# A change to a kernel

A Trainium2 kernel in Tile for eight cores. Each change is traced through the code before it is run; then its result is given, and at the end why.

## The inputs

From the reference program:

~~~python
kernel_name = 'mk_vit_tower_d1_tok_img1024_r4_765c38'
~~~

The reference program's inputs, by name, type and shape, before any split over the cores:

~~~text
x: bfloat16 [16, 3, 96, 96]
L0_tok_W: bfloat16 [256, 768]
L0_tok_b: bfloat16 [256]
L0_tok_class_token: bfloat16 [1, 1, 256]
L0_tok_pos_embedding: bfloat16 [1, 37, 256]
L0_attn_Wq: bfloat16 [256, 1024]
L0_attn_bq: bfloat16 [1024]
L0_attn_Wk: bfloat16 [256, 1024]
L0_attn_bk: bfloat16 [1024]
L0_attn_Wv: bfloat16 [256, 1024]
L0_attn_bv: bfloat16 [1024]
L0_attn_Wo: bfloat16 [1024, 256]
L0_attn_bo: bfloat16 [256]
L0_ffn_router_w: bfloat16 [256, 8]
L0_ffn_router_b: bfloat16 [8]
L0_ffn_w1: bfloat16 [8, 256, 1024]
L0_ffn_b1: bfloat16 [8, 1024]
L0_ffn_w2: bfloat16 [8, 1024, 256]
L0_ffn_b2: bfloat16 [8, 256]
~~~

## The kernel

This version passes the check below.

~~~python
import numpy as np
import ml_dtypes
import concourse.bass as bass
from concourse import mybir
from concourse.masks import make_identity
BF = mybir.dt.bfloat16
F32 = mybir.dt.float32
AF = mybir.ActivationFunctionType
ALU = mybir.AluOpType
AX = mybir.AxisListType
ET = mybir.EngineType
ALL = ("core_a", "core_b", "hbm")
GROUPS = [list(range(8))]
T = 74
N = 37
CAP = 93
BIG = 512.0
C_SEL, C_TRI, C_IOTA, C_NI = 0, 128, 202, 298
C_END = 384
def input_shard_spec():
    return {
        "x": (ALL, None, None, None),
        "L0_ffn_w1": (ALL, None, None),
        "L0_ffn_b1": (ALL, None),
        "L0_ffn_w2": (ALL, None, None),
        "L0_ffn_b2": (ALL, None),
    }
def _consts():
    c = np.zeros((128, C_END), np.float32)
    for n in range(T):
        i = n % N
        c[i, C_SEL + n] = 1.0
        c[37 if i == 0 else 38, C_SEL + n] = 1.0
    a = np.arange(T)
    c[:T, C_TRI:C_TRI + T] = (a[:, None] < a[None, :]) - BIG * np.eye(T)
    c[:, C_IOTA:C_IOTA + CAP] = np.arange(CAP)[None, :]
    for j in range(N):
        c[j, C_NI + j] = -1.0
        c[64 + j, C_NI + N + j] = -1.0
    return c.astype(ml_dtypes.bfloat16)
def kernel(tc, ins, outs):
    nc = tc.nc
    ins = {k: v[tuple(slice(None) for _ in v.shape)] for k, v in ins.items()}
    out = outs[0][:, :, :]
    consts = nc.inline_tensor(_consts(), name="cst")
    with (
        tc.sbuf_pool(name="sb", bufs=1) as sb,
        tc.psum_pool(name="pp", bufs=1) as pp,
        nc.allow_low_precision(reason="bf16 operands"),
        tc.manual_schedule(engines={ET.PE, ET.Activation, ET.DVE}),
    ):
        _body(tc, nc, ins, out, consts, sb, pp)
def _body(tc, nc, ins, out, consts, sb, pp):
    starters = {}
    keep = []
    def st(shape, dt, name):
        return sb.tile(shape, dt, name=name)
    def bank(slot, name, shape=(128, 512), dt=F32):
        keep.append(pp.tile(list(shape), dt, name=name, tag=f"bank{slot}", bufs=1))
        return keep[-1]
    def mm(o, lhsT, rhs, key):
        p0 = o.base_partition()
        q = tuple(range(p0 // 32, (p0 + o.shape[0] - 1) // 32 + 1))
        d = starters.setdefault(id(key), {})
        first = [x for x in q if x in d]
        assert len(first) in (0, len(q))
        nc.tensor.matmul(o, lhsT, rhs, start=not first, stop=True, skip_group_check=True)
        for x in q:
            d[x] = True
    xs = st([72, 768], BF, "xs")
    xr = st([72, 6, 128], BF, "xr")
    wn = st([128, 2, 768], BF, "wn")
    cst = st([128, C_END], BF, "cst")
    pb = st([128, 256], BF, "pb")
    wq = st([128, 2, 1024], BF, "wq")
    wk = st([128, 2, 1024], BF, "wk")
    wv = st([128, 2, 1024], BF, "wv")
    wo = st([128, 8, 256], BF, "wo")
    w1 = st([128, 2, 1024], BF, "w1")
    w2 = st([128, 8, 256], BF, "w2")
    rw = st([128, 2, 8], BF, "rw")
    bk = st([128, 128], BF, "bk")
    bv = st([128, 1024], BF, "bv")
    bq = st([128, 1024], BF, "bq")
    b1 = st([128, 1024], BF, "b1")
    bs = st([128, 520], BF, "bs")
    bo, b2, rb = bs[:, 0:256], bs[:, 256:512], bs[:, 512:520]
    def kxm(nm):
        a = ins[nm] if "attn" in nm else ins[nm][0]
        return a.rearrange("(c p) d -> p c d", p=128)
    nc.scalar.preload_act_table_set("natural_log_exp_and_others")
    nc.vector.memset(pb[:], 0.0)
    nc.sync.dma_start(out=xs[:], in_=ins["x"].rearrange("b c (g p) w -> (b c g) (p w)", p=8))
    nc.scalar.dma_start(out=wn[:, 0], in_=ins["L0_tok_W"][0:128, :])
    nc.sync.dma_start(out=wn[:, 1], in_=ins["L0_tok_W"][128:256, :])
    nc.scalar.dma_start(out=cst[:], in_=consts[:, :])
    nc.scalar.dma_start(out=pb[38:39, :], in_=ins["L0_tok_b"].unsqueeze(0))
    identt = st([128, 128], BF, "ident")
    make_identity(nc, identt[:])
    nc.gpsimd.dma_start(out=pb[37:38, :], in_=ins["L0_tok_class_token"][0])
    ident = identt[:]
    sel = cst[:, C_SEL:C_SEL + T]
    tri = cst[0:T, C_TRI:C_TRI + T]
    iota = cst[:, C_IOTA:C_IOTA + CAP]
    negI = [cst[b * 64:b * 64 + N, C_NI + b * N:C_NI + b * N + N] for b in range(2)]
    ones = st([128, 256], BF, "ones")
    nc.vector.memset(ones[:], 1.0)
    epsc = st([128, 1], F32, "epsc")
    nc.vector.memset(epsc[:], 1e-5)
    pT = st([128, 6, T], BF, "pT")
    nc.vector.memset(pT[:].rearrange("p k (b t) -> p k b t", b=2)[:, :, :, 0:1], 0.0)
    xnT = st([128, 2, 128], BF, "xnT")
    nc.vector.memset(xnT[:, :, N:64], 0.0)
    nc.vector.memset(bv[:], 0.0)
    nc.vector.memset(bk[:], 0.0)
    nc.vector.memset(bq[:], 0.0)
    fours = st([128, 64], BF, "fours")
    nc.vector.memset(fours[:], BIG / 128)
    c256 = st([128, 128], BF, "c256")
    nc.vector.memset(c256[:], 1.0 / 256)
    nc.vector.memset(bs[:], 0.0)
    pid = nc.vector.partition_id()
    def half(w, nm, hf):
        nc.sync.dma_start(out=w[:, :, hf * 512:hf * 512 + 512], in_=kxm(nm)[:, :, hf * 512:hf * 512 + 512])
    half(wk, "L0_attn_Wk", 0)
    nc.sync.dma_start(out=pb[0:37, :], in_=ins["L0_tok_pos_embedding"][0])
    half(wq, "L0_attn_Wq", 0)
    nc.sync.dma_start(out=bv[0:1, :], in_=ins["L0_attn_bv"].unsqueeze(0))
    nc.sync.dma_start(out=bq[0:1, :], in_=ins["L0_attn_bq"].unsqueeze(0))
    half(wk, "L0_attn_Wk", 1)
    half(wq, "L0_attn_Wq", 1)
    half(wv, "L0_attn_Wv", 0)
    half(wv, "L0_attn_Wv", 1)
    for w, nm, n in ((wo, "L0_attn_Wo", 2), (w1, "L0_ffn_w1", 2), (w2, "L0_ffn_w2", 4)):
        k = w.shape[1] // n
        for j in range(n):
            nc.sync.dma_start(out=w[:, j * k:j * k + k], in_=kxm(nm)[:, j * k:j * k + k])
    nc.gpsimd.dma_start(out=rw[:], in_=ins["L0_ffn_router_w"].rearrange("(c p) d -> p c d", p=128))
    nc.gpsimd.dma_start(out=rb[0:1, :], in_=ins["L0_ffn_router_b"].unsqueeze(0))
    nc.gpsimd.dma_start(out=bo[0:1, :], in_=ins["L0_attn_bo"].unsqueeze(0))
    nc.gpsimd.dma_start(out=b2[0:1, :], in_=ins["L0_ffn_b2"])
    def warm(o, n, cols=256):
        for _ in range(n):
            nc.tensor.matmul(o[:, 0:cols], ones[:, 0:128], ones[:, 0:cols], start=True, stop=True, skip_group_check=True)
    hps = [pp.tile([128, 512], F32, name=f"h{q}", bufs=1) for q in range(2)]
    hx = [hps[q][0:T, 0:128] for q in range(2)]
    cols = [slice(0, 128), slice(128, 256)]
    warm(hps[0], 9)
    warm(hps[1], 1)
    xrv = xr[:].rearrange("r w (p q) -> r w p q", p=8)
    xv = xs[:].rearrange("r (p w q) -> r w p q", p=8, w=6)
    nc.scalar.copy(xrv[:, 4:6], xv[:, 4:6])
    nc.scalar.dma_start(out=bk[0:8, :], in_=ins["L0_attn_bk"].rearrange("(c p) -> c p", p=128))
    for k in range(2):
        nc.vector.tensor_copy(xrv[:, 2 * k:2 * k + 2], xv[:, 2 * k:2 * k + 2])
    wT = st([128, 6, 256], BF, "wT")
    wps = {}
    def wtrans(dh):
        for q in range(2):
            wps[dh, q] = bank(2 + dh * 2 + q, f"wp{dh}{q}", (128, 3, 128), BF)
        for kt in range(6):
            nc.tensor.transpose(wps[dh, kt // 3][:, kt % 3, :], wn[:, dh, kt * 128:kt * 128 + 128], ident)
    def wevac(dh, q, eng):
        eng(wT[:, 3 * q:3 * q + 3, cols[dh]], wps[dh, q][:])
    xT = [bank(q, f"xT{q}", (128, 3, 72), BF) for q in range(2)]
    for gw in range(6):
        nc.tensor.transpose(xT[gw // 3][:, gw % 3, :], xr[:, gw, :], ident[0:72, 0:72])
    for q in range(2):
        for b in range(2):
            for half in range(2):
                o = pT[:].rearrange("p (c hf) t -> p c hf t", hf=2)[:, :, half, b * N + 1:b * N + 37].rearrange("p c (g w) -> p c g w", w=6)[:, :, :, q * 3:q * 3 + 3]
                i = xT[q][:].rearrange("p w (b c g h) -> p b h c g w", b=2, c=3, h=2)[:, b, half]
                (nc.vector.tensor_copy, nc.scalar.copy)[q](o, i)
    wtrans(0)
    wevac(0, 0, nc.scalar.copy)
    wevac(0, 1, nc.vector.tensor_copy)
    wtrans(1)
    wevac(1, 0, nc.scalar.copy)
    wevac(1, 1, nc.vector.tensor_copy)
    nc.vector.memset(b1[:], 0.0)
    nc.gpsimd.dma_start(out=b1[0:1, :], in_=ins["L0_ffn_b1"])
    for q in range(2):
        for kt in range(6):
            mm(hx[q], pT[:, kt, :], wT[:, kt, cols[q]], hps[q])
        mm(hx[q], sel, pb[:, cols[q]], hps[q])
    def stats(tag, lv, stt=None):
        mv = st([T, 2], F32, "mv" + tag)
        rs = st([T, 1], F32, "rs" + tag)
        if stt is None:
            stt = st([T, 2, 6], F32, "stt" + tag)
            for q in range(2):
                nc.vector.bn_stats(stt[:, q], hx[q])
        nc.vector.bn_aggr(mv[:], stt[:])
        nc.scalar.activation(lv, mv[:, 1:2], AF.Ln, bias=epsc[0:T, :])
        nc.scalar.activation(rs[:], lv, AF.Exp, scale=-0.5)
        return mv, rs
    q_ps = [bank(2, "q0"), bank(4, "q1")]
    v_ps = [bank(3, "v0"), bank(5, "v1")]
    biasT = st([128, 24], F32, "biasT")
    rwf = st([128, 2, 8], F32, "rwf")
    rwc = st([128, 2, 2, 8], BF, "rwc")
    xm = st([T, 256], BF, "xm")
    xn = st([T, 256], BF, "xn")
    for hf in range(2):
        mm(v_ps[hf][0:101, :], ones[:, 0:101], bv[:, hf * 512:hf * 512 + 512], v_ps[hf])
    btb = bank(0, "btb")
    mm(btb[:, 0:8], bk[:], ident[:, 0:8], btb)
    for q in range(2):
        mm(btb[:, 8:16], c256[:], rw[:, q, :], btb)
    for hf in range(2):
        for c4 in range(4):
            c = hf * 4 + c4
            mm(q_ps[hf][:, c4 * T:c4 * T + T], bq[:, c * 128:c * 128 + 128], ones[:, 0:T], q_ps[hf])
    mm(btb[:, 16:24], ones[:, 0:128], rb, btb)
    warm(btb[:, 256:512], 3)
    mv, rs = stats("a", bank(1, "lva")[0:T, 0:1])
    nc.scalar.copy(biasT[:], btb[:, 0:24])
    for q in range(2):
        nc.vector.tensor_scalar(xm[:, cols[q]], hx[q], mv[:, 0:1], None, op0=ALU.subtract)
    hb = st([T, 256], BF, "hb")
    for q in range(2):
        nc.scalar.copy(hb[:, cols[q]], hx[q])
    for q in range(2):
        nc.vector.tensor_scalar(xn[:, cols[q]], xm[:, cols[q]], rs[:], None, op0=ALU.mult)
    xo = xnT[:].rearrange("p q (b t) -> p q b t", b=2)[:, :, :, 0:N]
    for q in range(2):
        tpq = bank(q, f"tp{q}", (128, T), BF)
        nc.tensor.transpose(tpq[:], xn[:, cols[q]], ident[0:T, 0:T])
        i = tpq[:].rearrange("p (b t) -> p b t", b=2)
        if q == 0:
            nc.scalar.copy(xo[:, q], i)
        else:
            nc.vector.tensor_copy(xo[:, q], i)
    HC = 4 * N
    qT = [st([128, 4 * T + 32], BF, f"qT{hf}") for hf in range(2)]
    for hf in range(2):
        nc.vector.memset(qT[hf][:, 4 * T:], 0.0)
    kT = [st([128, 4 * T], BF, f"kT{hf}") for hf in range(2)]
    v = st([128, 1024], BF, "v")
    aT = st([128, 8, T], BF, "aT")
    MW = (64, 37)
    pt = {}
    k_ps = [None, None]
    def qk(hf, which, lo=0, hi=4):
        w = (wq, wk)[which]
        if which == 1 and lo == 0:
            k_ps[hf] = bank(hf, f"k{hf}")
        ps = (q_ps, k_ps)[which][hf]
        for q in range(2):
            for c4 in range(lo, hi):
                c = hf * 4 + c4
                mm(ps[:, c4 * T:c4 * T + T], w[:, q, c * 128:c * 128 + 128], xo[:, q], ps)
        s = slice(hf * 4 + lo, hf * 4 + hi)
        sT = slice(lo * T, hi * T)
        i = ps[:, lo * T:hi * T]
        if which == 0:
            nc.scalar.copy(qT[hf][:, sT], i)
        else:
            nc.vector.tensor_tensor(kT[hf][:, sT].rearrange("p (c t) -> p c t", t=T), i.rearrange("p (c t) -> p c t", t=T), biasT[:, s].unsqueeze(2).to_broadcast([128, hi - lo, T]), op=ALU.add)
    def vmm(hf, eng):
        ps = v_ps[hf]
        s = slice(hf * 512, hf * 512 + 512)
        for q in range(2):
            mm(ps[0:101, :], xnT[:, q, 0:101], wv[:, q, s], ps)
        eng(v[0:101, s], ps[0:101, :])
    S_ps = {}
    def scores(hf):
        for par in range(2):
            S_ps[hf, par] = bank(((2, 0), (4, 1))[hf][par], f"s{hf}{par}")
        for which in range(2):
            for c4 in range(4):
                for b in range(2):
                    for par in range(2):
                        r0 = par * 64
                        g = b if which else b ^ par
                        l, r = (kT[hf], qT[hf]) if which else (qT[hf], kT[hf])
                        t0 = c4 * T + b * N
                        mm(S_ps[hf, par][g * 64:g * 64 + MW[g], which * 256 + c4 * N:which * 256 + c4 * N + N], l[r0:r0 + 64, t0:t0 + MW[g]], r[r0:r0 + 64, t0:t0 + N], S_ps[hf, par])
    ms = {}
    def rowmax(hf):
        for par in range(2):
            m = ms[hf, par] = st([128, 4], BF, f"m{hf}{par}")
            nc.vector.tensor_reduce(m[0:101, :], S_ps[hf, par][0:101, 0:HC].rearrange("p (c j) -> p c j", j=N), axis=AX.X, op=ALU.max)
    pt = {}
    def probs(hf):
        for c4 in range(4):
            for b in range(2):
                for par in range(2):
                    g = b ^ par
                    mm(S_ps[hf, par][b * 64:b * 64 + MW[b], 256 + c4 * N:256 + c4 * N + N], ms[hf, par][g * 64:g * 64 + N, c4:c4 + 1].to_broadcast([N, MW[b]]), negI[g], S_ps[hf, par])
        for par in range(2):
            p = pt[hf, par] = st([128, HC], BF, f"p{hf}{par}")
            nc.scalar.activation(p[0:101, :], S_ps[hf, par][0:101, 256:256 + HC], AF.Exp)
    o_ps = {}
    ld = {}
    rd = {}
    def values(hf):
        for b in range(2):
            o_ps[hf, b] = bank(((3, 2), (0, 5))[hf][b], f"o{hf}{b}")
        for par in range(2):
            for b in range(2):
                mm(o_ps[hf, b][par * 64:par * 64 + 64, 256:256 + HC], ones[b * 64:b * 64 + N, 0:64], pt[hf, par][b * 64:b * 64 + N, :], o_ps[hf, b])
        for c4 in range(4):
            for b in range(2):
                for par in range(2):
                    hd = (hf * 4 + c4) * 2 + par
                    mm(o_ps[hf, b][par * 64:par * 64 + 64, c4 * N:c4 * N + N], v[b * 64:b * 64 + N, hd * 64:hd * 64 + 64], pt[hf, par][b * 64:b * 64 + N, c4 * N:c4 * N + N], o_ps[hf, b])
        for b in range(2):
            ld[hf, b] = o_ps[hf, b][:, 256:256 + HC]
            nc.scalar.activation(ld[hf, b], o_ps[hf, b][:, 256:256 + HC], AF.Ln)
    def norm(hf):
        for b in range(2):
            rd[hf, b] = st([128, HC], F32, f"rd{hf}{b}")
            nc.scalar.activation(rd[hf, b][:], ld[hf, b], AF.Exp, scale=-1.0)
            nc.vector.tensor_tensor(aT[:, hf * 4:hf * 4 + 4, b * N:b * N + N], o_ps[hf, b][:, 0:HC].rearrange("p (c i) -> p c i", c=4), rd[hf, b][:].rearrange("p (c i) -> p c i", c=4), op=ALU.mult)
    qk(0, 1)
    qk(0, 0)
    qk(1, 1)
    qk(1, 0)
    scores(0)
    rowmax(0)
    vmm(0, nc.scalar.copy)
    scores(1)
    rowmax(1)
    probs(0)
    vmm(1, nc.vector.tensor_copy)
    probs(1)
    values(0)
    nc.vector.tensor_tensor(rwf[:], rw[:], biasT[:, 8:16].unsqueeze(1).to_broadcast([128, 2, 8]), op=ALU.subtract)
    nc.vector.tensor_copy(rwc[:, 0], rwf[:])
    nc.vector.tensor_tensor(rwc[:, 1], rwf[:], rwc[:, 0], op=ALU.subtract)
    norm(0)
    values(1)
    for q in range(2):
        mm(hx[q], ones[:, 0:T], bo[:, cols[q]], hps[q])
    hT_ps = bank(1, "hT_ps")
    hTq = [hT_ps[:, q * T:q * T + T] for q in range(2)]
    for q in range(2):
        mm(hTq[q], hb[:, cols[q]], ident[0:T, 0:T], hT_ps)
        mm(hTq[q], bo[:, cols[q]], ones[:, 0:T], hT_ps)
    def wo_rows(cs):
        for q in range(2):
            for c in cs:
                mm(hx[q], aT[:, c, :], wo[:, c, cols[q]], hps[q])
    def wo_cols(cs):
        for q in range(2):
            for c in cs:
                mm(hTq[q], wo[:, c, cols[q]], aT[:, c, :], hT_ps)
    wo_rows(range(4))
    wo_cols(range(3))
    norm(1)
    wo_rows(range(4, 8))
    wo_cols(range(3, 8))
    hbT = st([128, 2, T], BF, "hbT")
    xm2 = st([T, 256], BF, "xm2")
    stt = st([T, 2, 6], F32, "sttb")
    lg = bank(3, "lg")
    for q in range(2):
        nc.vector.bn_stats(stt[:, q], hx[q])
    nc.scalar.copy(hbT[:].rearrange("p q t -> p (q t)"), hT_ps[:, 0:2 * T])
    warm(bank(0, "wx"), 2)
    mv, rs = stats("b", bank(4, "lvb")[0:T, 0:1], stt)
    for q in range(2):
        nc.vector.tensor_scalar(xm2[:, cols[q]], hx[q], mv[:, 0:1], None, op0=ALU.subtract)
    for q in range(2):
        for k in range(2):
            mm(lg[0:T, 0:8], hbT[:, q, :], rwc[:, k, q, :], lg)
    lgt = st([T, 8], F32, "lgt")
    nc.vector.scalar_tensor_tensor(lgt[:], lg[0:T, 0:8], rs[:], biasT[0:T, 16:24], op0=ALU.mult, op1=ALU.add)
    xb = st([T, 256], BF, "xb")
    xc = [slice(0, 96), slice(96, 256)]
    for q in range(2):
        nc.scalar.activation(xb[:, xc[q]], xm2[:, xc[q]], AF.Copy, scale=rs[:])
    m8 = st([T, 8], F32, "m8")
    nc.vector.max(m8[:], lgt[:])
    mask = st([T, 8], BF, "mask")
    nc.vector.tensor_scalar(mask[:], lgt[:], m8[:, 1:2], None, op0=ALU.is_ge)
    xall = st([T, 8, 256], BF, "xall")
    mall = st([T, 8, 8], BF, "mall")
    nm = st([T, 1], F32, "nm")
    nc.vector.tensor_scalar(nm[:], m8[:, 0:1], -1.0, None, op0=ALU.mult)
    ge = st([T, 8], F32, "ge")
    gs = st([T, 1], F32, "gs")
    nc.scalar.activation(ge[:], lgt[:], AF.Exp, bias=nm[:], accum_out=gs[:])
    nc.scalar.preload_act_table(AF.Gelu)
    gr = st([T, 1], F32, "gr")
    nc.vector.reciprocal(gr[:], gs[:])
    gw = st([T, 8], F32, "gw")
    nc.vector.tensor_scalar(gw[:], ge[:], gr[:], None, op0=ALU.mult)
    keys = [bank(0, "key0"), bank(2, "key1")]
    kvs = [k[0:T, 0:32] for k in keys]
    fs = [bank(4, "f0"), bank(5, "f1")]
    def fbias(c):
        f = fs[c // 2]
        mm(f[:, (c % 2) * CAP:(c % 2) * CAP + CAP], b1[:, c * 128:c * 128 + 128], ones[:, 0:CAP], f)
    for c in range(4):
        fbias(c)
    for q in range(2):
        mm(kvs[q], ones[:, 0:T], fours[:, 0:32], keys[q])
    hres = st([T, 256], F32, "hres")
    for q in range(2):
        nc.scalar.copy(hres[:, cols[q]], hx[q])
    eo = [hps[q][0:CAP, 256:384] for q in range(2)]
    def eo_mm(q, lhsT, rhs):
        nc.tensor.matmul(eo[q], lhsT, rhs[:, cols[q]], start=False, stop=True, skip_group_check=True)
    warm(bank(1, "we"), 6)
    St = [st([T, 2, CAP], BF, f"S{k}") for k in range(4)]
    St[3:] = [st([T, 1, CAP], BF, f"S{k}") for k in (6, 7)]
    ke = st([T, 2], F32, "ke")
    kall = st([T, 64], F32, "kall")
    ko = st([T, 8], F32, "ko")
    k3 = [kv.rearrange("p (r e) -> p r e", e=8) for kv in kvs]
    def onehot(r, n):
        k = k3[r // 4][:, r % 4:r % 4 + n, bass.ds(pid, 1)]
        nc.vector.tensor_tensor(St[r // 2][:, 0:n, :], iota[0:T].unsqueeze(1).to_broadcast([T, n, CAP]), k.to_broadcast([T, n, CAP]), op=ALU.is_equal)
    NP = 4
    W = 256 // NP
    oall = [st([CAP, 8, W], BF, f"oall{k}") for k in range(NP)]
    fall = st([T, 8, 256], BF, "fall")
    with tc.collective(replica_groups=GROUPS, shared_outs=[mall[:], xall[:], fall[:]] + [o[:] for o in oall], sems=3 + NP) as cc:
        s0, s1, s2 = cc.sems[0:3]
        so = cc.sems[3:]
        cc.remote_dma_broadcast_einops(xall[:, :, xc[0]], xb[:, xc[0]], remote_sem=s1, repeat="R p f -> S p R f")
        cc.remote_dma_broadcast_einops(mall[:], mask[:], remote_sem=s0, repeat="R p f -> S p R f")
        cc.remote_dma_broadcast_einops(xall[:, :, xc[1]], xb[:, xc[1]], remote_sem=s1, repeat="R p f -> S p R f")
        cc.wait_inc(s0, 16, acquire=[mall[:]])
        mf = mall[:].rearrange("p r e -> p (r e)")
        for q in range(2):
            mm(kvs[q], tri, mf[:, 32 * q:32 * q + 32], keys[q])
            for d in range(1, 4 + 4 * q):
                lo = max(d, 4 * q)
                mm(keys[q][0:T, 8 * lo - 32 * q:32], ones[0:T, 0:T], mf[:, 8 * (lo - d):8 * (4 + 4 * q - d)], keys[q])
        onehot(0, 2)
        onehot(2, 2)
        nc.vector.tensor_copy(ke[:].unsqueeze(2), k3[1][:, 2:4, bass.ds(pid, 1)])
        nc.gpsimd.tensor_scalar(St[4][:, 0, :], iota[0:T, :], ke[:, 1:2], None, op0=ALU.is_equal)
        onehot(4, 2)
        onehot(6, 1)
        cc.wait_inc(s1, 32, acquire=[xall[:]])
        for q in range(2):
            nc.vector.tensor_copy(kall[:, 32 * q:32 * q + 32], kvs[q])
        nc.vector.tensor_copy(ko[:].unsqueeze(1), kall[:].rearrange("p (r e) -> p r e", e=8)[:, bass.ds(pid, 1), :])
        warm(bank(3, "wf"), 2)
        xg = [bank(3, "xg0"), bank(1, "xg1")]
        for r in range(8):
            for dc in range(2):
                mm(xg[dc][:, 0:CAP], xall[:, r, dc * 128:dc * 128 + 128], (St[4][:, 0, :] if r == 7 else St[r // 2][:, r % 2, :]), xg[dc])
        fs += [bank(0, "f2"), bank(2, "f3")]
        for c in range(4, 8):
            fbias(c)
        for q in range(2):
            eo_mm(q, ones[:, 0:CAP], b2)
        xgT = st([128, 2, CAP], BF, "xgT")
        nc.vector.tensor_copy(xgT[:, 0, :], xg[0][:, 0:CAP])
        nc.scalar.copy(xgT[:, 1, :], xg[1][:, 0:CAP])
        order = (0, 1, 2, 3)
        hT = st([128, 8, CAP], BF, "hT")
        for c2 in range(4):
            f = fs[c2]
            for j in range(2):
                c = c2 * 2 + j
                for q in range(2):
                    mm(f[:, j * CAP:j * CAP + CAP], w1[:, q, c * 128:c * 128 + 128], xgT[:, q, :], f)
            nc.scalar.activation(hT[:, c2 * 2:c2 * 2 + 2, :].rearrange("p c t -> p (c t)"), f[:, 0:2 * CAP], AF.Gelu)
        So = st([T, 8, CAP], BF, "So")
        for e in range(8):
            nc.vector.tensor_scalar(So[:, e, :], iota[0:T, :], ko[:, e:e + 1], gw[:, e:e + 1], op0=ALU.is_equal, op1=ALU.mult)
        sp = bank(4, "sot", (128, 8, T), BF)
        SoT = st([CAP, 8, T], BF, "SoT")
        seq = [(0, 0), (0, 1), (1, 0), (1, 1), (0, 2), (0, 3), (1, 2), (0, 4), (0, 5), (0, 6), (0, 7)]
        for q, c in seq + [(1, c) for c in range(3, 8)]:
            eo_mm(q, hT[:, c, :], w2[:, c, :])
        eb = st([CAP, 256], BF, "eb")
        for q in range(2):
            (nc.vector.tensor_copy, nc.scalar.copy)[q](eb[:, cols[q]], eo[q])
        for e in range(8):
            nc.tensor.transpose(sp[0:CAP, e, :], So[:, e, :], ident[0:T, 0:T])
        nc.vector.tensor_copy(SoT[:], sp[0:CAP])
        for n in range(NP):
            cc.remote_dma_broadcast_einops(oall[n][:], eb[:, n * W:n * W + W], remote_sem=so[n], repeat="R p f -> S p R f")
        for n in range(NP):
            cc.wait_inc(so[n], 16, acquire=[oall[n][:]])
        fo = [st([T, W], BF, f"fo{n}") for n in range(NP)]
        for n, k in enumerate(order):
            cb_ps = bank((0, 2, 3, 1)[n], f"cmb{n}")
            for e in range(8):
                mm(cb_ps[0:T, 0:W], SoT[:, e, :], oall[n][:, e, :], cb_ps)
            nc.vector.tensor_tensor(fo[n][:], cb_ps[0:T, 0:W], hres[:, k * W:k * W + W], op=ALU.add)
        for n, k in enumerate(order):
            cc.remote_dma_broadcast_einops(fall[:, :, k * W:k * W + W], fo[n][:], remote_sem=s2, repeat="R p f -> S p R f")
        cc.wait_inc(s2, 16 * NP, acquire=[fall[:]])
    nc.sync.dma_start(out=out.rearrange("b n d -> (b n) d").rearrange("(r p) d -> p r d", p=T), in_=fall[:])
~~~

## The check

Each version is built for the chip and then run in the instruction-level simulator with its race detector on. The run must end, and the outputs must be finite and agree with the reference within bounds. A version can fail by a data race, a semaphore race, a deadlock, NaN or inf, wrong values, a read of memory that it has not written, or a refusal by the build. The simulator fills memory that was never written with NaN and refuses most reads of bytes that still belong to an earlier tile. Tile gives a tile its slot at its first write; tiles of one tag take their slots in the order in which the code first writes them, while other ready work may be reordered; a deadlock over slots is found when the kernel is built.

## Change 1, to the kernel above

~~~diff
--- before.py
+++ after.py
@@ -47,7 +47,7 @@
         tc.sbuf_pool(name="sb", bufs=1) as sb,
         tc.psum_pool(name="pp", bufs=1) as pp,
         nc.allow_low_precision(reason="bf16 operands"),
-        tc.manual_schedule(engines={ET.PE, ET.Activation, ET.DVE}),
+        tc.manual_schedule(engines={ET.PE, ET.Activation, ET.DVE, ET.Pool}),
     ):
         _body(tc, nc, ins, out, consts, sb, pp)
 def _body(tc, nc, ins, out, consts, sb, pp):
@@ -125,8 +125,8 @@
     half(wk, "L0_attn_Wk", 0)
     nc.sync.dma_start(out=pb[0:37, :], in_=ins["L0_tok_pos_embedding"][0])
     half(wq, "L0_attn_Wq", 0)
-    nc.sync.dma_start(out=bv[0:1, :], in_=ins["L0_attn_bv"].unsqueeze(0))
-    nc.sync.dma_start(out=bq[0:1, :], in_=ins["L0_attn_bq"].unsqueeze(0))
+    nc.gpsimd.dma_start(out=bv[0:1, :], in_=ins["L0_attn_bv"].unsqueeze(0))
+    nc.gpsimd.dma_start(out=bq[0:1, :], in_=ins["L0_attn_bq"].unsqueeze(0))
     half(wk, "L0_attn_Wk", 1)
     half(wq, "L0_attn_Wq", 1)
     half(wv, "L0_attn_Wv", 0)
@@ -145,7 +145,7 @@
     hps = [pp.tile([128, 512], F32, name=f"h{q}", bufs=1) for q in range(2)]
     hx = [hps[q][0:T, 0:128] for q in range(2)]
     cols = [slice(0, 128), slice(128, 256)]
-    warm(hps[0], 9)
+    warm(hps[0], 8)
     warm(hps[1], 1)
     xrv = xr[:].rearrange("r w (p q) -> r w p q", p=8)
     xv = xs[:].rearrange("r (p w q) -> r w p q", p=8, w=6)
@@ -214,14 +214,12 @@
     mm(btb[:, 16:24], ones[:, 0:128], rb, btb)
     warm(btb[:, 256:512], 3)
     mv, rs = stats("a", bank(1, "lva")[0:T, 0:1])
-    nc.scalar.copy(biasT[:], btb[:, 0:24])
     for q in range(2):
         nc.vector.tensor_scalar(xm[:, cols[q]], hx[q], mv[:, 0:1], None, op0=ALU.subtract)
     hb = st([T, 256], BF, "hb")
-    for q in range(2):
-        nc.scalar.copy(hb[:, cols[q]], hx[q])
-    for q in range(2):
-        nc.vector.tensor_scalar(xn[:, cols[q]], xm[:, cols[q]], rs[:], None, op0=ALU.mult)
+    nc.vector.tensor_scalar(xn[:, cols[0]], xm[:, cols[0]], rs[:], None, op0=ALU.mult)
+    nc.scalar.activation(xn[:, cols[1]], xm[:, cols[1]], AF.Copy, scale=rs[:])
+    nc.scalar.copy(biasT[:], btb[:, 0:24])
     xo = xnT[:].rearrange("p q (b t) -> p q b t", b=2)[:, :, :, 0:N]
     for q in range(2):
         tpq = bank(q, f"tp{q}", (128, T), BF)
@@ -317,6 +315,8 @@
     qk(0, 0)
     qk(1, 1)
     qk(1, 0)
+    for q in range(2):
+        nc.scalar.copy(hb[:, cols[q]], hx[q])
     scores(0)
     rowmax(0)
     vmm(0, nc.scalar.copy)
~~~

### Trace

1. Hunks in order.
 - `manual_schedule` gains `ET.Pool`: Pool instructions now keep written order.
 - The row loads `bv[0:1, :]` and `bq[0:1, :]` move from `nc.sync` to `nc.gpsimd`.
 - `warm(hps[0], 9)` becomes 8: bank h0, columns 0:256.
 - `biasT` copy (reads `btb`, bank0) moves down; the `hb` copies leave; `xn[:, 128:256]` moves from DVE to ACT.
 - The `hb` copies (read `hx[q]`, banks h0/h1) return after `qk(1, 0)`.

2. Does a fixed Pool order close a cycle in the preamble? Written Pool order is `make_identity`, class token into `pb[37:38]`, `bv`, `bq`, `rw`, `rb`, `bo`, `b2`, then `b1`. The class token needs `memset(pb[:], 0.0)`. `bv`, `bq`, `rb`, `bo` and `b2` need the DVE memsets of `bv`, `bq` and `bs`, all written early on DVE with no Pool input before them. Only `b1` needs a late one: `nc.vector.memset(b1[:], 0.0)` follows the `wevac` copies, which need PE transposes, which need `ident`. `ident` is first on Pool and waits for none of these. Every edge points backward in the text.

3. Does Pool then block inside the collective? The next explicit Pool work is `nc.gpsimd.tensor_scalar(St[4]...)`, needing `ke`. DVE writes `ke` after `onehot(0, 2)` and `onehot(2, 2)`, needing `keys` and `wait_inc(s0, 16)`. The broadcast that raises s0 on every core, `mall`, is written before that wait, and so are the `xall` first part and the `xall` second part. Which engine issues a broadcast or a wait is not printed. If it is Pool, the sends from `xb` and `mask` precede the s0 wait, and neither source uses `St`. The `oall` sends come after `tensor_scalar` and need `eb`; `eb` needs `xg`, which uses `St[4]` at r = 7, already issued. The `fall` sends need `fo`, after the so waits. Across cores each send is ahead of the wait it feeds, so no circle appears. Counts stay: s0 16, s1 32 for two sends, so 16, s2 64 for NP = 4.

4. Are the moved DMAs legal, and are their bytes ordered? Each is a one-row copy of 1024 elements; GpSimd DMAs write SBUF. No transpose is involved. `bv[0:1]` follows the whole-tile memset; the first reader is `mm(v_ps[hf][0:101, :], ones[:, 0:101], bv[...])`. `bq` is read in the `q_ps` loop. Both reads are written later under the same tile names, so Tile carries the RAW edges. The Trainium skill's DMA page requires the full completion count before data counts as landed; Tile generates that wait. Rows 1 to 127 are zeros from the memsets.

5. Does one fewer warm matmul leave a bit or byte unwritten? Each warm uses `start=True` over the same 256 columns, so 8 leaves the same bits as 9. Later `mm(hx[q], pT...)` starts with kt = 0 and clears the bank on quadrants 0..2. `eo_mm` with `start=False` writes columns 256:384 for 93 partitions, also quadrants 0..2, where bits are clear: its first write overwrites.

6. Can ACT do the new `xn` half? `xm[:, 128:256]` is written by DVE in the q = 1 subtract just before; `rs` is [74,1] F32, written by ACT's Exp in `stats`. ACTIVATE computes func(scale*in+bias) with a per-partition scale, in fp32, so the result equals the multiply, rounded to BF. The skill's ScalarE page lists copy among the cheap functions in every set, so no table change is needed. Same-engine RAW on `rs` is a real hazard, but Tile tracks it. DVE writes columns 0:128, ACT 128:256; the two transposes read both.

7. Does moving `biasT` strand bank0? ACT order is Ln, Exp, xn half, `biasT` copy, then `xo` q = 0. `tp0` takes bank0 at its first write, the PE transpose, which needs `btb` released by the `biasT` copy. That copy waits for `btb` matmuls and, through ACT order, for DVE's `xm`. `xm` needs `mv` and `hx`, not `tp0`. First `biasT` reader is the `kT` add in `qk(0, 1)`, later in text. `lva` in bank1 was last read by Exp, before `tp1`. This closes.

8. Is `hx` still intact for the late `hb` copies? After the sel matmul, the next writer of `hps` columns 0:128 is `mm(hx[q], ones[:, 0:T], bo...)`, after `values(1)`. `hb`'s first reader is `mm(hTq[q], hb...)`, after that too. ACT does the copies after the `qT` copies and before `probs`; they wait for nothing that waits on them. The WAR edge to the `bo` matmul protects the bank.

9. Nothing fails in the printed order. The riskiest access is the delayed `hb` read of `hx`, closed by the first overwrite sitting at the `bo` matmul; the residual doubt is Pool order around the unprinted collective internals, where program order gives no cycle. The forecast is a pass.

Verdict before the run: it passes the check (chance of passing: 88 in 100).

### Result

The version passed the check.

## Why change 1 passed

A near version deadlocked:

~~~text
concourse.bass_interp.DeadlockException: Deadlock detected!
Tile tp0_280 (needed by I-281, InstMatmult from kernel.py::225) is waiting for a slot of tag 'bank0' of pool 'pp' (bufs=1); all of that tag's slots are held by btb_250.
If the tiles on a line above must be live at the same time, raise bufs= for their tag or give some of them another tag.
Core 0, ins I-282, InstTensorCopy from kernel.py::228 deadlocked waiting for instruction I-281, InstMatmult from kernel.py::225 to complete in instruction I-282
Core 0, ins I-284, InstMatmult from kernel.py::225 deadlocked waiting for instruction I-281, InstMatmult from kernel.py::225 to start in instruction I-284
[cut]
~~~

From that version to this one:

~~~diff
--- before.py
+++ after.py
@@ -220,4 +220,5 @@
     nc.vector.tensor_scalar(xn[:, cols[0]], xm[:, cols[0]], rs[:], None, op0=ALU.mult)
     nc.scalar.activation(xn[:, cols[1]], xm[:, cols[1]], AF.Copy, scale=rs[:])
+    nc.scalar.copy(biasT[:], btb[:, 0:24])
     xo = xnT[:].rearrange("p q (b t) -> p q b t", b=2)[:, :, :, 0:N]
     for q in range(2):
@@ -229,5 +230,4 @@
         else:
             nc.vector.tensor_copy(xo[:, q], i)
-    nc.scalar.copy(biasT[:], btb[:, 0:24])
     HC = 4 * N
     qT = [st([128, 4 * T + 32], BF, f"qT{hf}") for hf in range(2)]
~~~

It could most easily have broken at bank0. `bank(...)` gives each slot its own tag with `bufs=1`, and the first transpose into `tp0` wants the slot that `btb` holds. The only reader of `btb` is `nc.scalar.copy(biasT[:], btb[:, 0:24])`. ACT is in `manual_schedule`, so it keeps written order. The rule, from the code and the message: on an engine kept in written order, the last read of the old tile must not stand behind an instruction that needs the next tile of that single-slot tag.

Here the copy stands before the transpose loop. It waits for the `btb` matmuls, already issued, and behind the ACT half of `xn`, which needs `xm` and `rs`; neither needs `tp0`. Then `btb` is released and the transpose can start.

The near version put the copy after the loop. ACT then met `nc.scalar.copy(xo[:, q], i)` first, which reads `tp0`; the second hunk numbers the `else:` after it 229, so it is line 228, I-282, the copy waiting for I-281. I-281, the matmult that needs `tp0`, waited for the slot "held by btb_250", whose release lay behind I-282 on ACT. I-284 waited for I-281 on PE. Moving this one line breaks the cycle.

On a chip. No chip run of this version is shown, and a pass in the simulator leaves that open.

The trace in hindsight. Step 7 decided it: it set out the ACT order "Ln, Exp, xn half, `biasT` copy, then `xo` q = 0" and tied `tp0` to the release of `btb`. Step 9 names the late `hb` read as the riskiest access; the near version's failure was at step 7's place instead. Steps 2 and 3 rested partly on left-out lines: the body of `make_identity` and the engine that issues the broadcasts. The pass settles that the fixed Pool order closes no cycle here. The waits were no danger here: `wait_inc` as written holds no engine by itself, and later accesses to the `acquire=` buffers wait for the count.

To carry over. When a change moves the last read of a PSUM tile on an engine kept in written order, check that it still stands before any instruction of that engine that needs the next tile of the same single-slot tag.
